# A change to a kernel

A Trainium2 kernel in raw Bass. Each change is traced through the code before it is run; then its result is given, and at the end why.

## The inputs

From the reference program:

~~~python
kernel_name = 'mk_decoder_preln_d2_seqx_r4_e7abf7'
~~~

The reference program's inputs, by name, type and shape:

~~~text
x: float32 [4, 512, 512]
ctx_1024: float32 [4, 512, 256]
L0_attn_in_proj_w: float32 [2048, 512]
L0_attn_conv_w: float32 [1024, 4]
L0_attn_conv_b: float32 [1024]
L0_attn_x_proj_w: float32 [160, 1024]
L0_attn_dt_ln_w: float32 [128]
L0_attn_B_ln_w: float32 [16]
L0_attn_C_ln_w: float32 [16]
L0_attn_dt_proj_w: float32 [1024, 128]
L0_attn_dt_bias: float32 [1024]
L0_attn_A_log: float32 [1024, 16]
L0_attn_D_skip: float32 [1024]
L0_attn_out_proj_w: float32 [512, 1024]
L0_xattn_Wq: float32 [512, 2048]
L0_xattn_Wk: float32 [256, 2048]
L0_xattn_Wv: float32 [256, 2048]
L0_xattn_Wo: float32 [2048, 512]
L0_xattn_gq: float32 [128]
L0_xattn_gk: float32 [128]
L0_ffn_gate_w: float32 [8, 512]
L0_ffn_W: float32 [512, 512]
L0_ffn_atoms: float32 [64, 4096]
L0_ffn_expert_atom_weights: float32 [8, 64]
L0_ffn_importance: float32 [8, 4096]
L0_ffn_mask_idx: int32 [4096]
L1_attn_Wq: float32 [512, 512]
L1_attn_Wk: float32 [512, 512]
L1_attn_Wv: float32 [512, 512]
L1_attn_Wo: float32 [512, 512]
L1_xattn_Wq: float32 [512, 512]
L1_xattn_bq: float32 [512]
L1_xattn_Wk: float32 [256, 512]
L1_xattn_bk: float32 [512]
L1_xattn_Wv: float32 [256, 512]
L1_xattn_bv: float32 [512]
L1_xattn_Wkv_dca: float32 [256, 1024]
L1_xattn_bkv_dca: float32 [1024]
L1_xattn_qn_w: float32 [32]
L1_xattn_qn_b: float32 [32]
L1_xattn_kn_w: float32 [32]
L1_xattn_kn_b: float32 [32]
L1_xattn_kn_dca_w: float32 [32]
L1_xattn_kn_dca_b: float32 [32]
L1_xattn_Wo: float32 [512, 512]
L1_xattn_bo: float32 [512]
L1_ffn_gate_w: float32 [12, 512]
L1_ffn_w1: float32 [12, 64, 512]
L1_ffn_w2: float32 [12, 512, 64]
L1_ffn_w3: float32 [12, 64, 512]
~~~

## The kernel

This version passes the check below. Parts that the changes do not touch are left out, as marked.

~~~python
import math
from contextlib import ExitStack, contextmanager
import numpy as np
import concourse.bass as bass
from concourse import mybir
F32 = mybir.dt.float32
BF16 = mybir.dt.bfloat16
I32 = mybir.dt.int32
U32 = mybir.dt.uint32
ALU = mybir.AluOpType
ACT = mybir.ActivationFunctionType
AX_X = mybir.AxisListType.X
ABSMAX = bass.bass_isa.ReduceOp.absmax
ds = bass.ds
P = 128
NB = 4
S = 512
H = 512
T = NB * S
# ... lines 20 to 24 left out
def section(nc, *names):
    with ExitStack() as ctx:
        sems = [ctx.enter_context(nc.semaphore(n, num=FIRST_SEM + k)) for k, n in enumerate(names)]
        with nc.Block() as block:
            yield (block, *sems)
        nc.all_engine_barrier(sems_to_clear=range(FIRST_SEM, FIRST_SEM + len(names)))
# ... lines 31 to 33 left out
    def after(self, ins):
        ins.then_inc(self.sem, 1)
        self.n += 1
        self.eng.wait_ge(self.sem, self.n)
def flat(ap):
    return ap.rearrange("p a n -> p (a n)")
def spread(ap, n):
    return ap.unsqueeze(1).broadcast_to([ap.shape[0], n, ap.shape[1]])
def along(ap, n):
    return ap.unsqueeze(2).broadcast_to([ap.shape[0], ap.shape[1], n])
def rsqrt(dve, own, r, v, t, steps=3):
# ... lines 45 to 48 left out
        own.after(dve.scalar_tensor_tensor(out=t, in0=t, scalar=-0.5, in1=v, op0=ALU.mult, op1=ALU.mult))
        own.after(dve.scalar_tensor_tensor(out=r, in0=t, scalar=1.5, in1=r, op0=ALU.add, op1=ALU.mult))
# ... lines 51 to 62 left out
def norm_all(nc, tag, xa, xT, ident, quant=None, loads=(), rows=None, gate=None, keep=None):
    NT, R = NB * TT, 4
    RX = NT if rows is not None or keep is not None else R
    GR = 1 if quant is not None else 2
# ... lines 67 to 72 left out
        ps = ctx.enter_context(nc.psum_tensor(f"nps_{tag}", [P, R, H], F32))
# ... lines 74 to 183 left out
        self.xa, self.xT, self.xn, self.banks, self.ident, self.groups = xa, xT, xn, banks, ident, groups
# ... lines 185 to 194 left out
        lo, hi = self.groups[g], self.groups[g + 1]
# ... lines 196 to 219 left out
DIN, RK, NS, KW = 1024, 128, 16, 4
CT = DIN // P
# ... lines 222 to 224 left out
PAD = 4
# ... lines 226 to 229 left out
ST = NSP // P
CELLS = H * H
def mamba(nc, A, x_dram, xa, u, gate, owq, dtq, zero, rmw, soft, sgd, bcd, kv, gqk, ident, identb):
    with ExitStack() as ctx:
        def sb(name, shape, dt, c=ctx):
            return c.enter_context(nc.sbuf_tensor(name, shape, dt))
# ... lines 236 to 265 left out
def entry(nc, A, x_dram, xa, xq, u, gate, owq, dtq, wq, cw, cb, dtb, dsk, a_neg, lnw, mx, mxa, winv, wsc, kk, rmw, zero, ident, identb):
    table, locu, tot = rmw[:3]
    rows = CELLS // 4
    zeros = spread(zero[:], rows // P * NE0 // S)
    NT, R = NB * TT, 4
    WC = 2 * DIN
    raw = u[:].rearrange("p c t -> p (c t)").bitcast(F32)
    rest = gate[:].rearrange("p c t -> p (c t)").bitcast(F32)
    near = rest[:, 2 * QCH:4 * QCH].rearrange("p (k n) -> p k n", k=2)
    idxb = rest[:, 0:NSP].bitcast(I32)
    low = rest[:, 0:NSP].rearrange("p (i q) -> p i q", q=P)
    copied_by_act = [t for t in range(NT) if t % 3]
    raw_x, raw_dt, raw_out = raw_weights(u, owq, dtq)
    with ExitStack() as ctx:
        def sb(name, shape, dt=F32):
            return ctx.enter_context(nc.sbuf_tensor(name, shape, dt))
# ... lines 282 to 296 left out
        row = sb("sp_row", [P, ST], I32)
# ... lines 298 to 305 left out
        ps = ctx.enter_context(nc.psum_tensor("nps_m", [P, R, 2 * H], BF16))
        ip = ctx.enter_context(nc.psum_tensor("sp_ps", [P, 3, 512], F32))
        with section(nc, *(f"en_w{c}" for c in range(HC)), *(f"en_x{b}" for b in range(NB)), "en_aw", "en_idx", "en_idxb",
# ... lines 309 to 340 left out
            def _(pool):
# ... lines 342 to 348 left out
                pool.affine_select(out=low, in_=eq[:], compare_op=ALU.is_gt, fill=0.0, base=0,
                                   pattern=[[0, ST], [-1, P]], channel_multiplier=1).then_inc(s_low, 1)
# ... lines 351 to 536 left out
        pool.indirect_dma_start(table, bass.IndirectOffsetOnAxis(ap=locu[:, k:k + 1], axis=0),
                                new[:, k % 2, :], None).then_inc(s_scatter, 16)
def in_proj_conv(nc, A, xa, xq, wq, hs, u, gate, owq, dtq, dwq, xwq, sgd, rmw, cw, cb, mx, mxa, winv, wsc, kk,
# ... lines 540 to 547 left out
    with ExitStack() as ctx:
        ps = ctx.enter_context(nc.psum_tensor("ip_ps", [P, 2, NB * S], F32))
# ... lines 550 to 559 left out
        with section(nc, "ip_mm", "ip_round", "ip_done", "cv_diag_s", "ip_own", "ip_scaled", "ip_silu", "ip_sg0", "ip_sg1",
# ... lines 561 to 575 left out
            def _(pe):
                for k, (what, i) in enumerate(steps):
# ... lines 578 to 584 left out
                    for b in range(NB):
# ... lines 586 to 590 left out
                        else:
                            first = i * P + (DIN if what == "gate" else 0)
# ... lines 593 to 632 left out
            def _(dve):
# ... lines 634 to 667 left out
                for k, (what, i) in enumerate(steps):
# ... lines 669 to 675 left out
                    if what == "hs":
                        to, v = hs[:, i, :, PAD:PAD + S], v.rearrange("p (b s) -> p b s", b=NB)
                    else:
                        to = (gate if what == "gate" else u)[:, i, :]
# ... lines 680 to 685 left out
def x_proj(nc, u, xwq, bct, dtq, lnw, kk, bcd, rmw, identb):
    with ExitStack() as ctx:
        def sb(name, shape, dt):
            return ctx.enter_context(nc.sbuf_tensor(name, shape, dt))
        ps = ctx.enter_context(nc.psum_tensor("xp_ps", [P, TT, 512], F32))
# ... lines 691 to 698 left out
        parts = ((0, RK), (RK, NS), (RK + NS, NS))
# ... lines 700 to 777 left out
KC = CC // P
STEPS = XH * NB
HALF_ROW = H // 2
# ... lines 781 to 783 left out
        def sb(name, shape, dt=F32):
            return ctx.enter_context(nc.sbuf_tensor(name, shape, dt))
# ... lines 786 to 883 left out
GS = 3
POOL_C = (1, 3, 5)
TILES = NB * CT
DT, SG = 3, 2
def scan(nc, A, xa, u, gate, dsk, a_neg, soft, sgd, bcd, kv, ssk, ident):
# ... lines 889 to 892 left out
    with ExitStack() as ctx:
        def sb(name, shape, dt=F32):
            return ctx.enter_context(nc.sbuf_tensor(name, shape, dt))
# ... lines 896 to 910 left out
        dA = ctx.enter_context(nc.psum_tensor("sc_dA", [P, 2, NG, S], F32))
# ... lines 912 to 922 left out
        with section(nc, "st_dA", "st_dBu", "st_h", "st_g", "st_y", "st_u", "st_yg", "st_yr", "st_yq", "st_gp",
# ... lines 924 to 935 left out
            def _(sp):
# ... lines 937 to 946 left out
                def rows(b, m):
# ... lines 948 to 1057 left out
            def _(act):
# ... lines 1059 to 1079 left out
                def skip(k):
                    if k:
                        act.wait_ge(s_y, (k - 1) * NCH + 1)
                    act.activation(du[:, 0, :], u[:, k % CT, columns(k)], ACT.Copy,
                                   scale=dsk[:, k % CT:k % CT + 1]).then_inc(s_u, 1)
                skip(0)
                for c in range(N):
# ... lines 1087 to 1096 left out
                    for n in range(NG):
                        at = m * NG + n
                        ins = act.activation(dA[:, c % 2, n, 1:S], dt[:, k % DT, 1:S], ACT.Exp,
                                             scale=a_neg[:, k % CT, at:at + 1])
# ... lines 1101 to 1139 left out
            def _(dve):
# ... lines 1141 to 1146 left out
                for c in range(N):
# ... lines 1148 to 1153 left out
                    to = g[:, c % GS] if m in POOL_C else dA[:, c % 2]
# ... lines 1155 to 1176 left out
        def sb(name, shape, dt):
            return ctx.enter_context(nc.sbuf_tensor(name, shape, dt))
        ps = ctx.enter_context(nc.psum_tensor("op_ps", [P, 4, H], F32))
# ... lines 1180 to 1240 left out
def cross0(nc, A, xa, xT, gqk, ident, table, d, keys, values, rkd):
    with ExitStack() as ctx:
        def sb(name, shape, dt=F32):
            return ctx.enter_context(nc.sbuf_tensor(name, shape, dt))
# ... lines 1245 to 1260 left out
        ps = ctx.enter_context(nc.psum_tensor("c0_ps", [P, 8, S], F32))
        QB, YB, OB, SB = 0, 1, 3, 4
        with section(nc, "c0_q", "c0_qe", "c0_ssq", "c0_var", "c0_S", "c0_bias", "c0_exp", "c0_PT", "c0_PTa", "c0_PTd",
# ... lines 1264 to 1302 left out
            def _(pool):
                pool.memset(ones[:], 1.0).then_inc(s_one, 1)
                pool.wait_ge(s_wT, 16)
                for k in range(2 * HC):
                    pool.wait_ge(s_raw, 16 * (k + 1))
                    c, lo = k // 2, k % 2 * HALF_ROW
# ... lines 1309 to 1434 left out
XR, YR, GR = 4, 3, 8
# ... lines 1436 to 1442 left out
    both = d[:].rearrange("p c e r -> p (c e r)")
    return both[:, 0:HC * T].rearrange("p (c t) -> p c t", c=HC), both[:, HC * T:].rearrange("p (t n) -> p t n", n=H)
def experts0(nc, A, d, spare, rows, parts, xa, ident, held, raw_kv):
    NTT = NB * TT
    NA = 2 * NTT
    TL = 2 * T // P + NE0 - 1
    with ExitStack() as ctx:
        def sb(name, shape, dt=F32):
            return ctx.enter_context(nc.sbuf_tensor(name, shape, dt))
        s_x = [held.enter_context(nc.semaphore(f"e0_x{q}")) for q in range(XR)]
        s_g = [held.enter_context(nc.semaphore(f"e0_g{q}")) for q in range(GR)]
        gw = sb("e0_gw", [P, HC, NE0])
        lps = ctx.enter_context(nc.psum_tensor("e0_lps", [P, S], F32))
# ... lines 1456 to 1470 left out
        yt = sb("e0_yt", [P, YR, H])
        gy = sb("e0_gy", [P, GR, H])
# ... lines 1473 to 1487 left out
        tile_f = sb("e0_tile_f", [P, TL])
        slot_f = sb("e0_slot_f", [P, P])
        token = sb("e0_token", [P, 2, NTT])
        lane = sb("e0_lane", [P, 1])
# ... lines 1492 to 1494 left out
        dst = sb("e0_dst", [P, 3, NA])
        dsi = sb("e0_dsi", [P, 3, NA], I32)
        row_u = sb("e0_row", [P, NA], U32)
        low = sb("e0_low", [P, NA, P], BF16)
        high = sb("e0_high", [P, NA, 2, TL], BF16)
        number = sb("e0_number", [P, TL])
        ids = sb("e0_ids", [P, TL], U32)
        cum = ctx.enter_context(nc.psum_tensor("e0_cum", [P, 2, NA * NE0], F32))
        whole = ctx.enter_context(nc.psum_tensor("e0_lst", [P, S], F32))
# ... lines 1504 to 1511 left out
        with section(nc, "nm_rs_a1", "nm_xn_a1", "nm_tr_a1", "nm_cp_a1", "k1_mm", "k1_ev", "k1_c0", "k1_c1", "k1_st0", "k1_st1", "k1_st2", "e0_it", "e0_M", "e0_cum", "e0_df", "e0_e2", "e0_rw", "e0_tei", "e0_low", "e0_lst",
# ... lines 1513 to 1543 left out
            def _(pool):
                own = Order(pool, s_ownp)
                pool.iota(it[:], pattern=[[0, NTT], [1, NE0]], base=0, channel_multiplier=0,
                          allow_small_or_imprecise_dtypes=True)
                pool.iota(slot_f[:], pattern=[[1, P]], base=0, channel_multiplier=0,
                          allow_small_or_imprecise_dtypes=True)
                pool.iota(tile_f[:], pattern=[[1, TL]], base=0, channel_multiplier=0,
                          allow_small_or_imprecise_dtypes=True)
                pool.iota(token[:], pattern=[[0, 2], [P, NTT]], base=0, channel_multiplier=0,
                          allow_small_or_imprecise_dtypes=True)
# ... lines 1554 to 1558 left out
                pool.affine_select(out=tri[:], in_=tri[:], compare_op=ALU.is_ge, fill=-1.0, base=0, pattern=[[1, P]],
                                   channel_multiplier=-1).then_inc(s_it, 1)
# ... lines 1561 to 1579 left out
            def _(pe):
                def product(n):
# ... lines 1582 to 1586 left out
                    if j < TT - 1:
                        pairs = [(cT[:, b % 2, c, j * P:(j + 1) * P], wkv[:, i, c, :]) for c in range(KC)]
                    else:
                        pairs = [(cl[:, b % 2, m, c, :], wkv[:, 2 * m + i, c, :]) for m in range(2) for c in range(KC)]
# ... lines 1591 to 1637 left out
            def _(act):
                def taken(n):
                    act.wait_ge(s_kmm, n + 1)
                    if n >= 3:
                        act.wait_ge(s_kst[n % 3], 16 * (n // 3))
                    act.activation(stage[:, n % 3, :], banks[n % 4], ACT.Copy).then_inc(s_kev, 1)
# ... lines 1644 to 1650 left out
                for i in range(TL):
# ... lines 1652 to 1654 left out
                    act.activation(de[:, i % 2], d[:, :, ds(e, 1), :].rearrange("p c a r -> p (c a) r"),
                                   ACT.Copy).then_inc(s_de, 1)
                act.wait_ge(s_de, TL)
# ... lines 1658 to 1668 left out
            def _(dve):
# ... lines 1670 to 1679 left out
                dve.wait_ge(s_it, 1)
                for k in range(2):
                    ins = dve.tensor_tensor(M[:, k * NTT:(k + 1) * NTT, :], it[:], along(tf[:, :, k], NE0), ALU.is_equal)
                ins.then_inc(s_M, 1)
                dve.tensor_tensor(rw[:, 0, :], top[:, :, 1], top[:, :, 0], ALU.subtract).then_inc(s_df, 1)
                dve.wait_ge(s_cum, 1)
# ... lines 1686 to 1707 left out
                for q in range(4):
                    lo, hi = q * NA // 4, (q + 1) * NA // 4
                    dve.tensor_tensor(low[:, lo:hi, :], spread(slot_f[:], hi - lo), along(dst[:, 1, lo:hi], P),
                                      ALU.is_equal).then_inc(s_low, 1)
# ... lines 1712 to 1715 left out
                dve.wait_ge(s_lst, 1)
                own.after(dve.tensor_reduce(number[:], lst.rearrange("p k i -> p i k"), AX_X, ALU.add))
                dve.tensor_copy(ids[:], number[:]).then_inc(s_ids, 1)
                dve.tensor_copy(row_u[:], dst[:, 0, :]).then_inc(s_row, 1)
# ... lines 1720 to 1723 left out
                def turned(i):
                    dve.wait_ge(s_xT, i + 1)
                    if i >= 2:
                        dve.wait_ge(s_y, i - 1)
                    dve.tensor_copy(xsT[:, i % 2], xps[:, i % 2]).then_inc(s_xe, 1)
                turned(0)
                for i in range(TL):
                    if i + 1 < TL:
                        turned(i + 1)
                    dve.wait_ge(s_y, i + 1)
                    if i >= YR:
                        dve.wait_ge(s_st[i % YR], 16 * (i // YR))
                    dve.tensor_copy(yt[:, i % YR, :], yps[:, i % 2, :]).then_inc(s_ye, 1)
                for n in range(NA):
                    j, k = divmod(n, 2)
                    dve.wait_ge(s_g[n % GR], 16 * (n // GR + 1))
                    if k:
                        dve.wait_ge(s_out, n)
                    dve.scalar_tensor_tensor(out=xa[:, j, :], in0=gy[:, n % GR, :], scalar=rw[:, 2 + k, j:j + 1],
                                             in1=xa[:, j, :], op0=ALU.mult, op1=ALU.add).then_inc(s_out, 1)
                    if k:
                        dve.wait_ge(s_out, n + 1)
# ... lines 1746 to 1749 left out
def attn1(nc, A, xa, d, spare, ident, raw_kv, kn, vn, kst, wqc):
    with ExitStack() as ctx:
        def sb(name, shape, dt=F32):
            return ctx.enter_context(nc.sbuf_tensor(name, shape, dt))
# ... lines 1754 to 1762 left out
        for dst, main, second in ((bk, "c1_bk", "c1_bkd"), (bv, "c1_bv", "c1_bvd")):
# ... lines 1764 to 1771 left out
        ps = ctx.enter_context(nc.psum_tensor("a1_ps", [P, 8, S], F32))
        gram, keyed, prob, zed, vo = (mats[:, :, i] for i in (0, 1, 0, 1, 0))
        with section(nc, "a1_w", "k1_b", "k1_kd", "k1_vd", "k1_ss", "k1_own", *(f"k1_kl{q}" for q in range(3)), *(f"k1_vl{q}" for q in range(3)),
# ... lines 1775 to 1778 left out
            s_mG, s_G, s_tr, s_low, s_mU, s_U, s_mS, s_bias, s_exp, s_wr, s_mZ, s_Z, s_mV, s_V, s_mY, s_ye, s_own = sems[12:]
            @block.sync
            def _(sp):
# ... lines 1782 to 1794 left out
                for i, (to, src) in enumerate(loads):
                    sp.dma_start(to, src).then_inc(s_w if i < HC else s_b, 16)
# ... lines 1797 to 1811 left out
            def _(pool):
                own = Order(pool, s_kown)
                pool.wait_ge(s_b, 16 * (len(loads) - HC))
                parts = ksq[:].rearrange("p (h d) -> p h d", d=HD)
# ... lines 1816 to 1821 left out
                for t in range(KV + HC + 1):
                    q, part = t % 3, t % TT // (TT - 1)
                    heads = kb[:, q, :].rearrange("p (h d) -> p h d", d=HD)
                    if t < KV:
                        pool.wait_ge(s_vl[q], 16 * (t // 3 + 1))
                        pool.tensor_tensor(vb[:, q, :], vb[:, q, :], bv[:, part, :], ALU.add).then_inc(s_vd, 1)
# ... lines 1828 to 1832 left out
                    if t >= KV:
                        pool.tensor_tensor(heads, heads, along(mean[:], HD), ALU.subtract).then_inc(s_kd, 1)
# ... lines 1835 to 1843 left out
            def _(pe):
# ... lines 1845 to 1861 left out
                def keys(b):
# ... lines 1863 to 1865 left out
                    pe.wait_ge(s_low, (b + 1) * (HC - 1))
# ... lines 1867 to 1872 left out
                def weighed(b):
                    pe.wait_ge(s_exp, (b + 1) * HC)
                    pe.wait_ge(s_wr, (b + 1) * HC)
                    for m in range(HC):
                        product(b, m, lambda c: prob[:, b % 2, c, m * P:(m + 1) * P], lambda c: wor[:, b % 2, c, :], s_mZ)
# ... lines 1878 to 1891 left out
            def _(act):
                def copies(b, out, done, sig, lo=lambda m: 0):
                    for m in range(HC):
                        act.wait_ge(done, b * HC + m + 1)
                        act.activation(out[:, b % 2, m, lo(m):S], ps[:, 4 * (b % 2) + m, lo(m):S], ACT.Copy).then_inc(sig, 1)
# ... lines 1897 to 1909 left out
            def _(dve):
                own = Order(dve, s_own)
                def mirrored(b):
                    for m in range(1, HC):
                        dve.wait_ge(s_tr, b * (HC - 1) + m)
                        dve.tensor_copy(gram[:, b % 2, m, 0:m * P], ps[:, 4 * (b % 2) + m, 0:m * P]).then_inc(s_low, 1)
# ... lines 1916 to 1958 left out
        def sb(name, shape, dt=F32, c=ctx):
            return c.enter_context(nc.sbuf_tensor(name, shape, dt))
# ... lines 1961 to 1979 left out
def qkv1(nc, A, wq, bq, bo, wo, aff, xT, kr, kn, vn, kst, kT, v, xa, ident, ctx):
    ps = ctx.enter_context(nc.psum_tensor("q1_ps", [P, 8, S], F32))
# ... lines 1982 to 1985 left out
    with section(nc, "q1_mm", "q1_ev", "q1_sq", "q1_nrm", "q1_kn", "q1_T", "q1_te", "q1_own", "q1_v", "q1_kl0",
# ... lines 1987 to 2053 left out
        def _(dve):
            own = Order(dve, s_own)
            def keyed(b):
# ... lines 2057 to 2060 left out
                dve.tensor_tensor(x, x, along(r, HD), ALU.mult).then_inc(s_kn, 1)
            def taken(b):
                if b >= 2:
                    dve.wait_ge(s_T, (TURNS.index(("q", b - 2)) + 1) * HC)
                for j in range(TT):
                    dve.wait_ge(s_mm, b * TT + j + 1)
                    dve.tensor_tensor(qr[:, b % 2, j, :], ps[:, j, :], bq[:], ALU.add).then_inc(s_ev, 1)
            def normalise(b):
# ... lines 2069 to 2073 left out
                dve.tensor_tensor(x, x, along(st[:, 2, :], HD), ALU.mult).then_inc(s_nrm, 1)
# ... lines 2075 to 2080 left out
def heads1(nc, qT, kT, v, wo, xa, ident, ctx):
    RING, PLACES = 3, TT + 1
    ps = ctx.enter_context(nc.psum_tensor("h1_ps", [P, 8, S], F32))
# ... lines 2084 to 2088 left out
    scale = HD ** -0.5
# ... lines 2090 to 2108 left out
    with section(nc, "h1_S", "h1_bias", "h1_exp", "h1_rl", "h1_pd", "h1_T", "h1_ea", "h1_O", "h1_Oe", "h1_Y", "h1_ye",
                 "h1_own") as (block, s_S, s_bias, s_exp, s_rl, s_pd, s_T, s_ea, s_O, s_Oe, s_Y, s_ye, s_own):
        @block.tensor
        def _(pe):
            def scores(s):
# ... lines 2114 to 2116 left out
                for i, h in enumerate(heads):
                    rows = slice(h * HD, (h + 1) * HD)
# ... lines 2119 to 2166 left out
        def _(act):
            def gathered(k):
# ... lines 2169 to 2172 left out
                if k % 2:
                    act.activation(oT[:, g, P:S], ps[:, OB, 0:S - P], ACT.Copy)
                    act.activation(oT[:, g, 0:P], ps[:, OB, S - P:S], ACT.Copy).then_inc(s_Oe, 1)
                else:
                    act.activation(oT[:, g, :], ps[:, OB, :], ACT.Copy).then_inc(s_Oe, 1)
            for s in range(N + 2):
                if s < N:
# ... lines 2180 to 2186 left out
                    act.activation(pr[:, q, :, MAIN:S], dc[:, q], ACT.Exp, scale=scale).then_inc(s_exp, 1)
                if s >= 2:
# ... lines 2189 to 2194 left out
                    act.activation(pT[:, 2 * pair:2 * pair + 2, :, slot(k, j), :],
                                   ps[:, PT:PT + 2, :].rearrange("p i (k q) -> p i k q", q=P), ACT.Copy).then_inc(s_ea, 1)
# ... lines 2197 to 2200 left out
        def _(dve):
# ... lines 2202 to 2206 left out
            for s in range(N + 2):
                if s < N:
                    q = s % RING
                    dve.wait_ge(s_S, s + 1)
                    dve.tensor_reduce(sm[:, q, 0, 1, :], score(s, MAIN, S), AX_X, ALU.max)
                    own.after(dve.tensor_reduce(sm[:, q, 0, 0, :], score(s, 0, MAIN), AX_X, ALU.max))
                    dve.tensor_tensor(dc[:, q], score(s, MAIN, S), along(sm[:, q, 0, 1, :], DCA), ALU.subtract)
                    dve.tensor_scalar(sm[:, q, 1, 0, :], sm[:, q, 0, 0, :], -scale, None, ALU.mult).then_inc(s_bias, 1)
                if 1 <= s <= N:
                    q = (s - 1) % RING
                    dve.wait_ge(s_exp, s)
                    own.after(dve.tensor_reduce(sm[:, q, 2, 1, :], pr[:, q, :, MAIN:S], AX_X, ALU.add))
# ... lines 2219 to 2224 left out
                    x = pr[:, q, :, MAIN:S]
                    dve.tensor_tensor(x, x, along(sm[:, q, 3, 1, :], DCA), ALU.mult).then_inc(s_pd, 1)
                if s >= 2 and finished(s - 2):
                    added(*finished(s - 2), YB)
            for j in range(TT):
                added(NB - 1, j, YB - j % 2 * 4)
NE1, FE, SLOTS = 12, 64, 2
CAP = math.ceil(T / NE1 * 1.25)
HALF = P
# ... lines 2234 to 2240 stand in the diff
    with ExitStack() as ctx:
# ... lines 2242 to 2248 stand in the diff
        lps = ctx.enter_context(nc.psum_tensor("e1_lps", [P, S], F32))
        with ExitStack() as c2:
            xT = c2.enter_context(nc.sbuf_tensor("e1_xT", [P, HC, T], F32))
            norm_all(nc, "e1", xa, xT, ident, loads=[(w13[:], A["e1_w13"]), (w2[:], A["e1_w2"])],
                     rows=rows, gate=(gw, A["e1_gwT"].rearrange("(c p) e -> p c e", p=P), lps))
        xs = sb("e1_xs", [P, XR1, H])
        xsT = sb("e1_xsT", [P, 2, 2, 2, ROOM])
        bs = sb("e1_bs", [FE, 2, ROOM])
# ... lines 2257 to 2263 stand in the diff
        w = sb("e1_w", [P, SLOTS, NTT])
        top = sb("e1_top", [P, NTT, 8])
        ti = sb("e1_ti", [P, NTT, 8], U32)
        tf = sb("e1_tf", [P, NTT, 8])
        it = sb("e1_it", [P, NTT, NE1])
        M = sb("e1_M", [P, NA, NE1])
        tot = sb("e1_tot", [P, NE1, NA])
        pre = sb("e1_pre", [P, NE1, NA])
        keep = sb("e1_keep", [P, NE1, NA])
        pos = sb("e1_pos", [P, NA, NE1])
        tri = sb("e1_tri", [P, P])
        ones = sb("e1_ones", [P, P])
        tile_f = sb("e1_tile_f", [P, TL])
# ... lines 2277 to 2308 stand in the diff
                own = Order(pool, s_ownp)
                pool.iota(it[:], pattern=[[0, NTT], [1, NE1]], base=0, channel_multiplier=0,
                          allow_small_or_imprecise_dtypes=True)
                pool.iota(slot_f[:], pattern=[[1, HALF]], base=0, channel_multiplier=0,
                          allow_small_or_imprecise_dtypes=True)
                pool.iota(tile_f[:], pattern=[[1, TL]], base=0, channel_multiplier=0,
# ... lines 2315 to 2321 stand in the diff
                pool.memset(keep[:, :, 0:1], 0.0)
# ... lines 2323 to 2345 stand in the diff
                pe.wait_ge(s_M, 1)
                pe.matmul(cum[:, 0, :], ones[:], M[:].rearrange("p a e -> p (a e)"), start=True, stop=True)
                pe.matmul(cum[:, 1, :], tri[:], M[:].rearrange("p a e -> p (a e)"), start=True, stop=True).then_inc(s_cum, 1)
                for a in range(NA):
                    pe.wait_ge(s_low, a * 4 // NA + 1)
                    ins = pe.matmul(lst, low[:, a, :], high[:, a].rearrange("p k i -> p (k i)"), start=(a == 0),
                                    stop=(a == NA - 1))
                ins.then_inc(s_lst, 1)
                def turned(e):
                    if e >= 2:
                        pe.wait_ge(s_xe, e - 1)
                    for h in range(2):
                        t = 2 * e + h
                        pe.wait_ge(s_x[t % XR1], 16 * (t // XR1 + 1))
                        for c in range(HC):
                            ins = pe.transpose(turned_ps(e)[:, c // 2, c % 2, h * HALF:(h + 1) * HALF],
                                               xs[:, t % XR1, c * P:(c + 1) * P], ident[:])
                        ins.then_inc(s_xT, 1)
                def hidden(e):
                    pe.wait_ge(s_xe, e + 1)
                    if e >= 2:
                        pe.wait_ge(s_ab, e - 1)
                    for c in range(HC):
                        ins = pe.matmul(hidden_ps(e), w13[:, c, e, :], xsT[:, e % 2, c // 2, c % 2, :], start=(c == 0),
                                        stop=(c == HC - 1))
                    ins.then_inc(s_h, 1)
                def outputs(e):
                    pe.wait_ge(s_hT, e + 1)
                    for h in range(2):
                        if e:
# ... lines 2376 to 2382 stand in the diff
                    if e < NE1:
                        hidden(e)
                    if e:
                        outputs(e - 1)
            @block.scalar
            def _(act):
                act.wait_ge(s_cen, 1)
                act.activation(ex[:], lg[:], ACT.Exp).then_inc(s_ex, 1)
                for e in range(NE1 + 1):
                    if e < NE1:
                        act.wait_ge(s_h, e + 1)
                        if e >= 2:
                            act.wait_ge(s_ab, e - 1)
                        act.activation(bs[:, e % 2, :], hidden_ps(e)[FE:2 * FE, :], ACT.Copy).then_inc(s_bs, 1)
                        act.wait_ge(s_ab, e + 1)
                        if e >= 2:
                            act.wait_ge(s_y, 2 * (e - 1))
                        act.activation(hT[:, e % 2, :], ab[:, e % 2, :], ACT.Silu).then_inc(s_hT, 1)
                    if e:
# ... lines 2402 to 2409 stand in the diff
                own.after(dve.tensor_copy(lg[:].rearrange("p j e -> p (j e)"), lps[:, 0:NTT * NE1]))
                own.after(dve.tensor_reduce(sm[:, 0, :], lg[:], AX_X, ALU.max))
                dve.tensor_tensor(lg[:], lg[:], along(sm[:, 0, :], NE1), ALU.subtract).then_inc(s_cen, 1)
                dve.wait_ge(s_ex, 1)
                own.after(dve.tensor_reduce(sm[:, 1, :], ex[:], AX_X, ALU.add))
                own.after(dve.reciprocal(sm[:, 2, :], sm[:, 1, :]))
                own.after(dve.tensor_tensor(ex[:], ex[:], along(sm[:, 2, :], NE1), ALU.mult))
                for j in range(NTT):
                    ins = dve.max(top[:, j, :], ex[:, j, :])
                own.after(ins)
                for j in range(NTT):
# ... lines 2421 to 2423 left out
                dve.wait_ge(s_it, 1)
                for k in range(SLOTS):
                    ins = dve.tensor_tensor(M[:, k * NTT:(k + 1) * NTT, :], it[:], along(tf[:, :, k], NE1), ALU.is_equal)
                ins.then_inc(s_M, 1)
                own.after(dve.tensor_tensor(sm[:, 3, :], top[:, :, 0], top[:, :, 1], ALU.add))
                own.after(dve.reciprocal(sm[:, 3, :], sm[:, 3, :]))
                own.after(dve.tensor_tensor(w[:], top[:, :, 0:SLOTS].rearrange("p j k -> p k j"),
                                            spread(sm[:, 3, :], SLOTS), ALU.mult))
                dve.wait_ge(s_cum, 1)
                own.after(dve.tensor_copy(tot[:], cum[:, 0, :].rearrange("p (a e) -> p e a", e=NE1)))
                own.after(dve.tensor_tensor_scan(pre[:].rearrange("p e a -> p (e a)"), keep[:].rearrange("p e a -> p (e a)"),
                                                 tot[:].rearrange("p e a -> p (e a)"), 0.0, ALU.mult, ALU.add))
# ... lines 2436 to 2442 stand in the diff
                dve.tensor_scalar(first, rank, -1.0, None, ALU.add)
                own.after(dve.tensor_scalar(half, rank, float(HALF), None, ALU.is_gt))
                dve.scalar_tensor_tensor(out=hi, in0=expert, scalar=2.0, in1=half, op0=ALU.mult, op1=ALU.add)
                own.after(dve.scalar_tensor_tensor(out=lo, in0=half, scalar=-float(HALF), in1=first, op0=ALU.mult,
# ... lines 2447 to 2473 stand in the diff
                    if e < NE1:
                        dve.wait_ge(s_bs, e + 1)
                        if e >= 2:
                            dve.wait_ge(s_hT, e - 1)
                        dve.tensor_tensor(ab[:, e % 2, :], hidden_ps(e)[0:FE, :], bs[:, e % 2, :], ALU.mult).then_inc(s_ab, 1)
                    if e:
# ... lines 2480 to 2494 stand in the diff
    rows = nc.dram_tensor("token_rows", (T, H), F32, kind="Internal").ap()
    soft = tuple(nc.dram_tensor(n, (NB * CT, P, S), F32, kind="Internal").ap() for n in ("scan_dt", "scan_dtu"))
    keys = nc.dram_tensor("cross_keys", (XH * NB, P, S), F32, kind="Internal").ap()
    values = nc.dram_tensor("cross_values", (XH * NB, P, TT, XD), F32, kind="Internal").ap()
    rkd = nc.dram_tensor("cross_rk", (XH * NB, S), F32, kind="Internal").ap()
    sgd = nc.dram_tensor("scan_gate", (CT, P, T), F32, kind="Internal").ap()
    bcd = nc.dram_tensor("scan_bc", (2 * NS, T), BF16, kind="Internal").ap()
    raw_kv = nc.dram_tensor("cross1_raw", (NB * TT, 2, P, H), F32, kind="Internal").ap()
# ... lines 2503 to 2505 left out
    parts = nc.dram_tensor("expert_rows", ((2 * T // P + NE0 - 1) * P, H), F32, kind="Internal").ap()
    with ExitStack() as ctx:
        ident = ctx.enter_context(nc.sbuf_tensor("ident", [P, P], F32))
        identb = ctx.enter_context(nc.sbuf_tensor("identb", [P, P], BF16))
        constants(nc, ident, identb)
        locu = ctx.enter_context(nc.sbuf_tensor("locu", [P, ST], U32))
# ... lines 2512 to 2514 left out
        s_gather = ctx.enter_context(nc.semaphore("table_gather"))
        s_scatter = ctx.enter_context(nc.semaphore("table_scatter"))
        rmw = (table, locu, tot, old, new, s_gather, s_scatter)
        assert NB * CT == ST
        xa = ctx.enter_context(nc.sbuf_tensor("xa", [P, NB * TT, H], F32))
        with ExitStack() as c1:
            u = c1.enter_context(nc.sbuf_tensor("u", [P, CT, T], BF16))
            gqk = c1.enter_context(nc.sbuf_tensor("c0_gqk", [P, 1], F32))
            spare = first_columns(u)
            with ExitStack() as c2:
                gate = c2.enter_context(nc.sbuf_tensor("gate", [P, CT, T], BF16))
                owq = c2.enter_context(nc.sbuf_tensor("owq", [P, CT, H], BF16))
                dtq = c2.enter_context(nc.sbuf_tensor("dtq", [P, T], BF16))
                zero = c2.enter_context(nc.sbuf_tensor("zero", [P, S], F32))
                mamba(nc, A, x_dram, xa, u, gate, owq, dtq, zero, rmw, soft, sgd, bcd, (keys, values, rkd), gqk, ident,
                      identb)
            d = c1.enter_context(nc.sbuf_tensor("e0_d", [P, HC, NE0, H], F32))
            cross0(nc, A, xa, spare, gqk, ident, table, d, keys, values, rkd)
            experts0(nc, A, d, spare, rows, parts, xa, ident, ctx, raw_kv)
# ... lines 2534 to 2540 stand in the diff
    d = {"x": i["x"]}
    for n in ("in_proj_w", "x_proj_w", "dt_proj_w", "out_proj_w"):
        d[n + "T"] = c(i["L0_attn_" + n].T)
    for n in ("conv_b", "dt_bias", "D_skip"):
        d[n] = c(i["L0_attn_" + n].reshape(CT, P).T)
    for n in ("conv_w", "A_log"):
        d[n] = c(i["L0_attn_" + n].reshape(CT, P, -1).transpose(1, 0, 2))
    d["ln_ws"] = np.concatenate([i["L0_attn_dt_ln_w"], i["L0_attn_B_ln_w"], i["L0_attn_C_ln_w"]])
    d["gqk"] = np.stack([i["L0_xattn_gq"], i["L0_xattn_gk"]], axis=1)
    d["ctxT"] = c(i["ctx_1024"].reshape(T, CC).T)
    d["c0_wq"] = c(i["L0_xattn_Wq"].reshape(HC, P, XH, XD).transpose(2, 1, 0, 3))
    kv = np.stack([i["L0_xattn_Wk"].reshape(KC, P, XH, XD), i["L0_xattn_Wv"].reshape(KC, P, XH, XD)], axis=3)
# ... lines 2553 to 2556 left out
    d["importanceT"] = c(i["L0_ffn_importance"].T)
    d["mask_idx"] = i["L0_ffn_mask_idx"]
    d["mask_idxT"] = c(i["L0_ffn_mask_idx"].reshape(ST, P).T)
    d["e0_gwT"] = c(i["L0_ffn_gate_w"].T)
    d["e0_wT"] = c(i["L0_ffn_W"].T)
# ... lines 2562 to 2585 left out
def kernel(**inputs):
# ... lines 2587 to 2589 left out
    arrays, A = {}, {}
    for name, a in _laid_out(inputs).items():
        arrays[f"in_{name}_dram"] = a
        A[name] = nc.dram_tensor(f"in_{name}_dram", a.shape, mybir.dt.from_np(a.dtype), kind="ExternalInput").ap()
# ... lines 2594 to 2597 left out
~~~

## The check

Each version is built for the chip and then run in the instruction-level simulator with its race detector on. The run must end, and the outputs must be finite and agree with the reference within bounds. A version can fail by a data race, a semaphore race, a deadlock, NaN or inf, wrong values, a read of memory that it has not written, or a refusal by the build. The simulator fills memory that was never written with NaN and refuses most reads of bytes that still belong to an earlier tile.

## Change 1, to the kernel above

~~~diff
--- before.py
+++ after.py
@@ -2234,7 +2234,7 @@
 ROOM = 2 * HALF
 NTT = NB * TT
 XR1, YR1 = 6, 4
-def experts1(nc, A, rows, parts, xa, out, ident, held):
+def experts1(nc, A, rows, xa, out, ident, held):
     NA = SLOTS * NTT
     TL = 2 * NE1
     assert CAP <= ROOM
@@ -2242,7 +2242,8 @@
         def sb(name, shape, dt=F32):
             return ctx.enter_context(nc.sbuf_tensor(name, shape, dt))
         s_x = [held.enter_context(nc.semaphore(f"e1_x{q}")) for q in range(XR1)]
-        s_g = [held.enter_context(nc.semaphore(f"e1_g{q}")) for q in range(GR)]
+        tokens = out.rearrange("b s c -> (b s) c")
+        tiles = out.rearrange("b (j p) c -> p (b j) c", p=P)
         gw = sb("e1_gw", [P, HC, NE1])
         w13 = sb("e1_w13", [P, HC, NE1, 2 * FE])
         w2 = sb("e1_w2", [FE, NE1, H])
@@ -2257,7 +2258,6 @@
         ab = sb("e1_ab", [FE, 2, ROOM])
         hT = sb("e1_hT", [FE, 2, ROOM])
         yt = sb("e1_yt", [P, YR1, H])
-        gy = sb("e1_gy", [P, GR, H])
         lg = sb("e1_lg", [P, NTT, NE1])
         ex = sb("e1_ex", [P, NTT, NE1])
         sm = sb("e1_sm", [P, 4, NTT])
@@ -2277,32 +2277,34 @@
         slot_f = sb("e1_slot_f", [P, HALF])
         token = sb("e1_token", [P, SLOTS, NTT])
         lane = sb("e1_lane", [P, 1])
-        dst = sb("e1_dst", [P, 8, SLOTS, NTT])
-        row_u = sb("e1_row", [P, NA], U32)
+        dst = sb("e1_dst", [P, 7, SLOTS, NTT])
+        pieces = sb("e1_pieces", [P, 3, NA], BF16)
+        rest = sb("e1_rest", [P, 2, NA])
+        part = sb("e1_part", [P, NA, 3, TL], BF16)
+        wl = sb("e1_wl", [P, TL])
+        unused = sb("e1_unused", [P, TL])
+        to = sb("e1_to", [P, TL], U32)
         low = sb("e1_low", [P, NA, HALF], BF16)
         high = sb("e1_high", [P, NA, 2, TL], BF16)
+        pairs = sb("e1_pairs", [P, NA, TL], BF16)
         number = sb("e1_number", [P, TL])
         ids = sb("e1_ids", [P, TL], U32)
         ps = ctx.enter_context(nc.psum_tensor("e1_ps", [P, 7, S], F32))
         cum = ps[:, 5:7, 0:NA * NE1]
         lst = ps[:, 4, 0:2 * TL]
+        wls = ps[:, 6, 0:3 * TL]
         def turned_ps(e):
             return ps[:, 2 * (e % 2):2 * (e % 2) + 2, 0:2 * ROOM].rearrange("p a (c t) -> p a c t", c=2)
         def hidden_ps(e):
             return lps[:, 0:ROOM] if e % 2 else ps[:, 4, 0:ROOM]
-        with section(nc, "e1_it", "e1_cen", "e1_exs", "e1_M", "e1_cum", "e1_low", "e1_lst", "e1_ids", "e1_row", "e1_xT", "e1_xe",
-                     "e1_h", "e1_bs", "e1_ab", "e1_hT", "e1_y", "e1_ya", "e1_yd", "e1_cmb", "e1_out", "e1_own", "e1_ownp",
-                     *(f"e1_st{q}" for q in range(YR1))) as (
-                block, s_it, s_cen, s_ex, s_M, s_cum, s_low, s_lst, s_ids, s_row, s_xT, s_xe, s_h, s_bs, s_ab, s_hT, s_y, s_ya,
-                s_yd, s_cmb, s_out, s_own, s_ownp, *s_st):
+        with section(nc, "e1_it", "e1_cen", "e1_exs", "e1_M", "e1_cum", "e1_low", "e1_lst", "e1_ids", "e1_part", "e1_wls", "e1_wl", "e1_xT", "e1_xe",
+                     "e1_h", "e1_bs", "e1_ab", "e1_hT", "e1_y", "e1_ya", "e1_yd", "e1_sum", "e1_out", "e1_own", "e1_ownp") as (
+                block, s_it, s_cen, s_ex, s_M, s_cum, s_low, s_lst, s_ids, s_part, s_wls, s_wl, s_xT, s_xe, s_h, s_bs, s_ab, s_hT, s_y, s_ya,
+                s_yd, s_sum, s_out, s_own, s_ownp):
             @block.sync
             def _(sp):
-                for t in range(TL):
-                    sp.wait_ge(s_ya if t % 2 else s_yd, t // 2 + 1)
-                    sp.dma_start(parts[t * HALF:(t + 1) * HALF, :], yt[:, t % YR1, :]).then_inc(s_st[t % YR1], 16)
                 for j in range(NTT):
-                    sp.wait_ge(s_cmb, SLOTS * (j + 1))
-                    sp.dma_start(out[:, j, :], xa[:, j, :]).then_inc(s_out, 16)
+                    sp.dma_start(tiles[:, j, :], xa[:, j, :]).then_inc(s_out, 16)
                 sp.wait_ge(s_out, 16 * NTT)
             @block.gpsimd
             def _(pool):
@@ -2315,7 +2317,7 @@
                           allow_small_or_imprecise_dtypes=True)
                 pool.iota(token[:], pattern=[[0, SLOTS], [P, NTT]], base=0, channel_multiplier=0,
                           allow_small_or_imprecise_dtypes=True)
-                pool.iota(lane[:], pattern=[[0, 1]], base=0, channel_multiplier=1, allow_small_or_imprecise_dtypes=True)
+                pool.iota(lane[:], pattern=[[0, 1]], base=1, channel_multiplier=1, allow_small_or_imprecise_dtypes=True)
                 pool.memset(ones[:], 1.0)
                 pool.memset(tri[:], 0.0)
                 own.after(pool.memset(keep[:], 1.0))
@@ -2323,23 +2325,29 @@
                 pool.affine_select(out=tri[:], in_=tri[:], compare_op=ALU.is_ge, fill=-1.0, base=0, pattern=[[1, P]],
                                    channel_multiplier=-1).then_inc(s_it, 1)
                 pool.wait_ge(s_ids, 1)
-                for t in range(TL):
+                def taken(t):
                     if t >= XR1:
                         pool.wait_ge(s_xT, t - XR1 + 1)
                     pool.indirect_dma_start(xs[:, t % XR1, :], None, rows,
                                             bass.IndirectOffsetOnAxis(ap=ids[:, t:t + 1], axis=0)
                                             ).then_inc(s_x[t % XR1], 16)
-                pool.wait_ge(s_row, 1)
-                for q in range(YR1):
-                    pool.wait_ge(s_st[q], 16 * len(range(q, TL, YR1)))
-                for n in range(NA):
-                    j, k = divmod(n, SLOTS)
-                    if n >= GR:
-                        pool.wait_ge(s_cmb, n - GR + 1)
-                    a = k * NTT + j
-                    pool.indirect_dma_start(gy[:, n % GR, :], None, parts,
-                                            bass.IndirectOffsetOnAxis(ap=row_u[:, a:a + 1], axis=0)
-                                            ).then_inc(s_g[n % GR], 16)
+                def given(t):
+                    pool.wait_ge(s_ya if t % 2 else s_yd, t // 2 + 1)
+                    pool.indirect_dma_start(tokens, bass.IndirectOffsetOnAxis(ap=to[:, t:t + 1], axis=0),
+                                            yt[:, t % YR1, :], None, bounds_check=T - 1, oob_is_err=False,
+                                            compute_op=ALU.add).then_inc(s_sum, 16)
+                for t in range(XR1):
+                    taken(t)
+                pool.wait_ge(s_out, 16 * NTT)
+                for e in range(NE1):
+                    for t in range(2 * e + XR1, 2 * e + XR1 + 2):
+                        if t < TL:
+                            taken(t)
+                    if e:
+                        pool.wait_ge(s_sum, 32 * e)
+                    for t in (2 * e, 2 * e + 1):
+                        given(t)
+                pool.wait_ge(s_sum, 32 * NE1)
             @block.tensor
             def _(pe):
                 pe.wait_ge(s_it, 1)
@@ -2376,7 +2384,14 @@
                             pe.wait_ge(s_ya if h else s_yd, e)
                         pe.matmul(ps[:, 5 + h, :], hT[:, e % 2, h * HALF:(h + 1) * HALF], w2[:, e, :], start=True,
                                   stop=True).then_inc(s_y, 1)
+                def weighed():
+                    pe.wait_ge(s_part, 1)
+                    for a in range(NA):
+                        ins = pe.matmul(wls, low[:, a, :], part[:, a].rearrange("p k i -> p (k i)"), start=(a == 0),
+                                        stop=(a == NA - 1))
+                    ins.then_inc(s_wls, 1)
                 turned(0)
+                weighed()
                 for e in range(NE1 + 1):
                     if e + 1 < NE1:
                         turned(e + 1)
@@ -2402,8 +2417,10 @@
                         t = 2 * (e - 1) + 1
                         act.wait_ge(s_y, t + 1)
                         if t >= YR1:
-                            act.wait_ge(s_st[t % YR1], 16 * (t // YR1))
-                        act.activation(yt[:, t % YR1, :], ps[:, 6, :], ACT.Copy).then_inc(s_ya, 1)
+                            act.wait_ge(s_sum, 32 * ((t - YR1) // 2 + 1))
+                        if e == 1:
+                            act.wait_ge(s_wl, 1)
+                        act.activation(yt[:, t % YR1, :], ps[:, 6, :], ACT.Copy, scale=wl[:, t:t + 1]).then_inc(s_ya, 1)
             @block.vector
             def _(dve):
                 own = Order(dve, s_own)
@@ -2436,7 +2453,7 @@
                 own.after(dve.tensor_tensor(pos[:], cum[:, 1, :].rearrange("p (a e) -> p a e", e=NE1),
                                             pre[:].rearrange("p e a -> p a e"), ALU.add))
                 own.after(dve.tensor_tensor(pos[:], pos[:], M[:], ALU.mult))
-                rank, over, half, first, hi, lo, row, expert = (dst[:, i] for i in range(8))
+                rank, over, half, first, hi, lo, expert = (dst[:, i] for i in range(7))
                 own.after(dve.tensor_reduce(rank.rearrange("p k j -> p (k j)"), pos[:], AX_X, ALU.add))
                 dve.tensor_copy(expert, tf[:, :, 0:SLOTS].rearrange("p j k -> p k j"))
                 dve.tensor_scalar(over, rank, float(CAP), None, ALU.is_gt)
@@ -2447,27 +2464,37 @@
                                                    op1=ALU.add))
                 own.after(dve.scalar_tensor_tensor(out=lo, in0=over, scalar=2.0 * T, in1=lo, op0=ALU.mult, op1=ALU.add))
                 hi, lo, group = (x.rearrange("p k j -> p (k j)") for x in (hi, lo, token[:]))
-                own.after(dve.tensor_tensor(high[:, :, 1, :], spread(tile_f[:], NA), along(hi, TL), ALU.is_equal))
-                own.after(dve.tensor_tensor(high[:, :, 0, :], high[:, :, 1, :], along(group, TL), ALU.mult))
-                own.after(dve.tensor_scalar(high[:, :, 1, :], high[:, :, 1, :], lane[:], None, ALU.mult))
+                own.after(dve.tensor_tensor(pairs[:], spread(tile_f[:], NA), along(hi, TL), ALU.is_equal))
+                dve.tensor_tensor(high[:, :, 0, :], pairs[:], along(group, TL), ALU.mult)
+                own.after(dve.tensor_scalar(high[:, :, 1, :], pairs[:], lane[:], None, ALU.mult))
                 for q in range(4):
                     a, z = q * NA // 4, (q + 1) * NA // 4
                     dve.tensor_tensor(low[:, a:z, :], spread(slot_f[:], z - a), along(lo[:, a:z], HALF),
                                       ALU.is_equal).then_inc(s_low, 1)
-                dve.scalar_tensor_tensor(out=row, in0=expert, scalar=float(ROOM), in1=first, op0=ALU.mult, op1=ALU.add)
-                own.after(dve.tensor_scalar(over, over, -1.0, 1.0, ALU.mult, ALU.add))
-                dve.tensor_tensor(w[:], w[:], over, ALU.mult)
-                own.after(dve.tensor_tensor(row, row, over, ALU.mult))
-                dve.tensor_copy(row_u[:], row.rearrange("p k j -> p (k j)")).then_inc(s_row, 1)
                 dve.wait_ge(s_lst, 1)
                 own.after(dve.tensor_reduce(number[:], lst.rearrange("p (k i) -> p i k", k=2), AX_X, ALU.add))
-                dve.tensor_copy(ids[:], number[:]).then_inc(s_ids, 1)
+                dve.tensor_scalar(unused[:], number[:], 0.0, float(T), ALU.is_equal, ALU.mult)
+                own.after(dve.tensor_scalar(number[:], number[:], 1.0, None, ALU.subtract))
+                dve.tensor_scalar(ids[:], number[:], 0.0, None, ALU.max).then_inc(s_ids, 1)
+                dve.scalar_tensor_tensor(out=to[:], in0=unused[:], scalar=1.0 + 1.0 / T, in1=number[:], op0=ALU.mult, op1=ALU.add)
+                whole = w[:].rearrange("p k j -> p (k j)")
+                own.after(dve.tensor_copy(pieces[:, 0], whole))
+                own.after(dve.tensor_tensor(rest[:, 0], whole, pieces[:, 0], ALU.subtract))
+                own.after(dve.tensor_copy(pieces[:, 1], rest[:, 0]))
+                own.after(dve.tensor_tensor(rest[:, 1], rest[:, 0], pieces[:, 1], ALU.subtract))
+                own.after(dve.tensor_copy(pieces[:, 2], rest[:, 1]))
+                for i in range(3):
+                    ins = dve.tensor_tensor(part[:, :, i, :], pairs[:], along(pieces[:, i], TL), ALU.mult)
+                ins.then_inc(s_part, 1)
                 def turned(e):
                     dve.wait_ge(s_xT, 2 * (e + 1))
                     if e >= 2:
                         dve.wait_ge(s_h, e - 1)
                     dve.tensor_copy(xsT[:, e % 2], turned_ps(e)).then_inc(s_xe, 1)
                 turned(0)
+                dve.wait_ge(s_wls, 1)
+                dve.tensor_reduce(wl[:], wls.rearrange("p (k i) -> p i k", k=3), AX_X, ALU.add).then_inc(s_wl, 1)
+                dve.wait_ge(s_wl, 1)
                 for e in range(NE1 + 1):
                     if e + 1 < NE1:
                         turned(e + 1)
@@ -2480,15 +2507,8 @@
                         t = 2 * (e - 1)
                         dve.wait_ge(s_y, t + 1)
                         if t >= YR1:
-                            dve.wait_ge(s_st[t % YR1], 16 * (t // YR1))
-                        dve.tensor_copy(yt[:, t % YR1, :], ps[:, 5, :]).then_inc(s_yd, 1)
-                for n in range(NA):
-                    j, k = divmod(n, SLOTS)
-                    dve.wait_ge(s_g[n % GR], 16 * (n // GR + 1))
-                    if k:
-                        dve.wait_ge(s_cmb, n)
-                    dve.scalar_tensor_tensor(out=xa[:, j, :], in0=gy[:, n % GR, :], scalar=w[:, k, j:j + 1],
-                                             in1=xa[:, j, :], op0=ALU.mult, op1=ALU.add).then_inc(s_cmb, 1)
+                            dve.wait_ge(s_sum, 32 * ((t - YR1) // 2 + 1))
+                        dve.tensor_scalar(yt[:, t % YR1, :], ps[:, 5, :], wl[:, t:t + 1], None, ALU.mult).then_inc(s_yd, 1)
 def program(nc, A, out):
     x_dram = A["x"].rearrange("b (j p) c -> p (b j) c", p=P)
     table = nc.dram_tensor("sparse_table", (CELLS + P, NE0), F32, kind="Internal").ap()
@@ -2534,7 +2554,7 @@
             kst = c1.enter_context(nc.sbuf_tensor("k1_st", [P, 3, NB * TT * NH1], F32))
             attn1(nc, A, xa, d, spare, ident, raw_kv, kn, vn, kst, wqc)
             cross1(nc, A, xa, d, spare, ident, kn, vn, kst, wqc)
-        experts1(nc, A, rows, parts, xa, out.rearrange("b (j p) c -> p (b j) c", p=P), ident, ctx)
+        experts1(nc, A, rows, xa, out, ident, ctx)
 def _laid_out(inputs):
     i = {k: np.asarray(v) for k, v in inputs.items()}
     c = np.ascontiguousarray
~~~

### Trace

1. The diff, hunk by hunk.
 - Signature: `parts` goes; `out` arrives as the 3-D output. `s_g` and `gy` go; `tokens` and `tiles` are two views of `out`.
 - Tiles: `dst` loses one plane, `row_u` goes; `pieces`, `rest`, `part`, `wl`, `unused`, `to`, `pairs` are new. `wls` is PSUM bank 6, columns 0..71.
 - Semaphores: `s_row`, `s_cmb`, `s_st` go; `s_part`, `s_wls`, `s_wl`, `s_sum` come.
 - Sync: stores `xa` to `tiles` at once.
 - Pool: `lane` starts at 1; gathers interleave with accumulating scatters `given(t)`; the combine gathers go.
 - PE: `weighed()` after `turned(0)`.
 - ACT and DVE: `yt` is scaled by `wl` and waits on `s_sum`. DVE builds `to`, `ids`, `part`, `wl`; the combine loop goes.
 - Caller: passes `out` unrearranged.

2. Constants: T = 2048, NTT = 16, NA = 32, TL = 24, CAP = ceil(213.3) = 214, ROOM = 256. The section names number 24 (`e1_it` to `e1_ownp`), and the unpacking takes 24 after `block`. Space: `gy` frees 8·512·4 = 16384 B per partition. The additions are `part` 4608 B, `pairs` 1536 B and some hundreds more, so SBUF shrinks. PSUM is still 7 banks plus `lps`.

3. Is the slot-to-token arithmetic right? `high[:, :, 0, :]` holds 128·j, at most 1920, and `high[:, :, 1, :]` holds lane+1, 1 to 128; bf16 carries both exactly. An occupied slot gives number = token + 1; an empty one gives 0. `unused` is T where number is 0. After the subtraction, an empty slot has -1, so `ids` is 0 through `ALU.max`, and `to` is 2048·(1 + 1/2048) - 1 = 2048. An occupied slot has `to` = token. With `bounds_check=T - 1`, index 2048 falls outside and `oob_is_err=False` asks for it to be skipped. Values agree.

4. Orders among those DVE lines. `unused` reads `number`, then the in-place subtraction rewrites it: a read followed by a later write on one engine, with no wait between them. `own.after` on the subtraction then covers both before `ids` and `to`. `to` is written after the `s_ids` increment; does Pool read it too early? `given(0)` first waits `s_yd` ≥ 1, which comes from a DVE instruction many steps later, past several `own.after` waits. `given(1)` follows it on Pool. Closed.

5. Are dropped pairs still dropped, now that `w` is no longer masked? `lo` gets `2.0 * T` where `over` is set, so `low` has no match and both `lst` and `wls` receive zero. With rank at most 214, `lo` is at most 85 in the second half. The removed masking is covered.

6. Weight pieces: `pieces[:, 0]`, `rest[:, 0]`, `pieces[:, 1]`, `rest[:, 1]`, `pieces[:, 2]` are each followed by `own.after`. Three bf16 pieces carry essentially the fp32 weight. `pairs` is 0 or 1, so `part` is exact. `w[P, k, j]` flattens to a = k·16 + j, the index of `M` and `low`. The matmul's output partition is the slot, so `wl[:, t]` is the scale of row slot in tile t. It multiplies `ps` rows of the same slot. All operands are bf16 into fp32 PSUM.

7. Bank 6 has three uses: `cum`, `wls`, and `ps[:, 6, :]` for odd outputs. `cum` is last read by the `pos` add, before `s_part`, on which `weighed` waits. `outputs(0)` has no wait under `if e:`; can it overwrite `wls` while DVE reads it? It waits `s_hT` ≥ 1, which ACT raises after `s_ab` ≥ 1, which DVE raises inside its loop after `dve.wait_ge(s_wl, 1)`. The wls read is complete. The Trainium skill says ScalarE, VectorE and TensorE must not meet in one bank and quadrant; this chain keeps them apart. `hidden_ps(0)` on bank 4 follows `s_xe`, after `lst` was reduced.

8. Does the start deadlock? Pool issues gathers 0..5 after `s_ids`. PE runs `turned(0)` and then waits `s_part`. DVE raises `s_part` before its own `turned(0)`, so neither blocks the other. DVE waits `s_wls` after copying `turned(0)`; PE needs nothing from that copy for `weighed`. ACT waits `s_wl` at e == 1, which DVE has set.

9. Does interleaving starve PE? Pool e=0 takes tiles 6, 7 (`s_xT` ≥ 1, 2, from `turned(0)`), then waits for output 0. PE reaches `outputs(0)` in loop e=1 after `turned(2)`, tiles 4, 5: present. Pool e=1 takes 8, 9 (`s_xT` ≥ 3, 4). PE loop e=2 needs tiles 6, 7 before `outputs(1)`: issued. Middle, Pool e=5: tiles 16, 17 need `s_xT` ≥ 11, 12, from `turned(5)`, done in PE loop 4. `outputs(5)` in loop 6 needs `turned(7)`, tiles 14, 15, issued at Pool e=4. Pool's last gathers are at e=8, tiles 22, 23; e=9..11 only give. No cycle.

10. Ring `yt`: t=4 and t=5 wait `s_sum` ≥ 32, both scatters of expert 0. t=22 waits 32·((22-4)//2 + 1) = 320, expert 9, which held tile 18 in the same slot. Could 320 be met by mixed increments? Pool waits `s_sum` ≥ 32·e before it issues expert e, so every scatter of the earlier experts is full before one of expert e adds, and every wait on `s_sum` is for a multiple of 32, both scatters of an expert. That answers the skill's warning about two DMAs sharing a semaphore. The last wait is 32·12 = 384.

11. Accumulation into `out`. Sync's sixteen stores total 256 on `s_out`; Pool waits 256 before the first scatter. `xa` has no writer left in this section, and the earlier section ends in `all_engine_barrier`. The DMA page warns that an accumulate reads its destination and writes later, with nothing holding the bytes. Two scatters of one expert are in flight together: `given(2e)` and `given(2e+1)`. Can they name one token? A token has two top entries, for two experts, and appears once per expert, at one rank; the halves are disjoint. Across experts `s_sum` separates them. Empty slots all carry 2048 and are to be skipped. Duplicate indices within one DMA are therefore only the skipped ones. Whether the race detector compares actual rows or the whole `tokens` view is not settled by the lines, which leaves a residual risk.

12. Legality: the accumulate is issued from Pool, where the Trainium skill places accumulating DMAs. Both sides are fp32, so there is no cast. `wl[:, t:t + 1]` is an fp32 per-partition scalar for DVE and a scale for ACT. Each DVE instruction reading PSUM has one PSUM tensor. Empty slots read row 0 of `rows`, finite, and `yt` is scaled by zero, so no NaN arises.

13. Weighing: values, banks, rings and semaphore counts all close. The riskiest access is the pair of concurrent accumulating scatters into `tokens`, closed by disjoint rows within an expert and `pool.wait_ge(s_sum, 32 * e)` between experts. The forecast is a pass, with a race report on that pair as the main alternative.

Verdict before the run: it passes the check (chance of passing: 76 in 100).

### Result

The version passed the check.

## Why change 1 passed

A near version failed with a data race:

~~~text
PsumBankConflict: PSUM bank conflict (core 0): DVE READ(e1_ps) and the earlier PE WRITE(e1_ps) both use PSUM bank 5, partitions 0-31, and nothing orders them: the earlier instruction is PE instruction #7225 and engine DVE is only synchronized with PE instructions through #7213.
Prior Instruction I-28949 :  PE Matmult out=[dt.float32@e1_ps_set+2048:[[3584, 128], [1, 256]]] in=[dt.float32@e1_xsT_set+768:[[2048, 128], [1, 256]], dt.float32@e1_w13_set+4608:[[6144, 128], [1, 128]]] start_tensor_calc=False stop_tensor_calc=True tile_size=(128, 128) tile_position=(0, 0)  update:S[e1_h]++1
[cut]
~~~

From that version to this one:

~~~diff
--- before.py
+++ after.py
@@ -2293,5 +2293,5 @@
         cum = ps[:, 5:7, 0:NA * NE1]
         lst = ps[:, 4, 0:2 * TL]
-        wls = ps[:, 4, ROOM:ROOM + 3 * TL]
+        wls = ps[:, 6, 0:3 * TL]
         def turned_ps(e):
             return ps[:, 2 * (e % 2):2 * (e % 2) + 2, 0:2 * ROOM].rearrange("p a (c t) -> p a c t", c=2)
~~~

The tightest place is the DVE read of the weight sums. DVE runs `turned(0)`, which raises `s_xe`, before `dve.wait_ge(s_wls, 1)` and the reduce of `wls`. So `hidden(0)`, which waits `s_xe` at 1, may write `ps[:, 4, 0:ROOM]` while that reduce is still to come.

In the near version `wls` lay at `ps[:, 4, ROOM:ROOM + 3 * TL]`: other columns, same bank. The PE write in the message, at `e1_ps_set+2048` (4·512) with `w13` offset 4608 and `S[e1_h]++1`, is the last matmul of `hidden(0)`. The DVE read is likely the `wl` reduce, as the message does not print it: from #7213, the eight transposes of `turned(1)` and four matmuls of `hidden(0)` lead to #7225.

With `wls = ps[:, 6, 0:3 * TL]`, the next PE writer of that bank is `outputs(0)`. It waits `s_hT`, which follows `s_ab`, which DVE raises only after `dve.wait_ge(s_wl, 1)`. The deciding rule is in the message and the Trainium skill's PSUM page: two engines must be ordered per bank and quadrant, disjoint columns included. A chip run of either version is not run.

The trace in hindsight. Step 7 decided it: it followed bank 6 from `cum` through `wls` to `outputs(0)` and closed it by `s_wl`, `s_ab` and `s_hT`, the very order whose absence on the other bank the near run reports. The recounted values hold: 24 semaphores, `s_sum` at 320 for t=22, 384 at the end, `lo` at most 85, empty slots at 2048. The result settles step 11's open doubt for this run: the checker did not report the two accumulating scatters of one expert as a race. Among the premises that rest on left-out lines are step 11's two different experts per token (lines 2421 to 2423, between `dve.max` and `M`) and step 12's finite row 0 of `rows` (the body of `norm_all`).

To carry over. When a change parks a new PSUM result in a bank that another matmul reuses, find the next writer of that whole bank and check that it waits for the read; free columns do not help.
